# A change to a kernel

A Trainium2 kernel in raw Bass. Each change is traced through the code before it is run; then its result is given, and at the end why.

## The inputs

The reference program's inputs, by name, type and shape:

~~~text
L0_attn_x: float32 [2, 1024, 128]
L0_attn_ln_l_g: float32 [128]
L0_attn_ln_l_b: float32 [128]
L0_attn_ln_g_g: float32 [128]
L0_attn_ln_g_b: float32 [128]
L0_attn_wl_in: float32 [384, 128]
L0_attn_bl_in: float32 [384]
L0_attn_wl_out: float32 [128, 128]
L0_attn_bl_out: float32 [128]
L0_attn_wg_in: float32 [384, 128]
L0_attn_bg_in: float32 [384]
L0_attn_wg_out: float32 [128, 128]
L0_attn_bg_out: float32 [128]
L0_ffn_index_b: int32 [256]
L0_ffn_index_t: int32 [256]
L0_ffn_sw1: float32 [64, 128]
L0_ffn_sb1: float32 [64]
L0_ffn_sw2: float32 [64, 128]
L0_ffn_sb2: float32 [64]
L0_ffn_sw3: float32 [128, 64]
L0_ffn_sb3: float32 [128]
L0_ffn_s_ln_g: float32 [64]
L0_ffn_s_ln_b: float32 [64]
L0_ffn_sg_w: float32 [1, 128]
L0_ffn_sg_b: float32 [1]
L0_ffn_eg_w: float32 [8, 128]
L0_ffn_eg_b: float32 [8]
L0_ffn_exp_bias: float32 [8]
L0_ffn_ew1: float32 [8, 64, 128]
L0_ffn_eb1: float32 [8, 64]
L0_ffn_ew2: float32 [8, 64, 128]
L0_ffn_eb2: float32 [8, 64]
L0_ffn_ew3: float32 [8, 128, 64]
L0_ffn_eb3: float32 [8, 128]
L0_ffn_sel_ln_g: float32 [64]
L0_ffn_sel_ln_b: float32 [64]
L1_attn_w_q: float32 [16, 64, 128]
L1_attn_w_k: float32 [16, 64, 128]
L1_attn_w_v: float32 [16, 64, 128]
L1_attn_w_o: float32 [128, 1024]
L1_ffn_gate_w: float32 [128, 8]
L1_ffn_w1: float32 [8, 128, 512]
L1_ffn_b1: float32 [8, 512]
L1_ffn_w2: float32 [8, 512, 128]
L1_ffn_b2: float32 [8, 128]
L2_attn_ln_w: float32 [2, 128]
L2_attn_ln_b: float32 [2, 128]
L2_attn_Wk: float32 [2, 128, 128]
L2_attn_Wv: float32 [2, 128, 128]
L2_attn_Wr: float32 [2, 128, 128]
L2_attn_Wo: float32 [2, 128, 128]
L2_ffn_wg1: float32 [128, 32]
L2_ffn_bg1: float32 [32]
L2_ffn_wg2: float32 [32, 8]
L2_ffn_w_in: float32 [8, 128, 256]
L2_ffn_w_out: float32 [8, 256, 128]
L3_attn_Wq: float32 [16, 128, 8]
L3_attn_Wk: float32 [16, 128, 8]
L3_attn_Wv: float32 [16, 128, 8]
L3_attn_gn_weight: float32 [128]
L3_attn_gn_bias: float32 [128]
L3_attn_Wout: float32 [128, 128]
L3_ffn_Wg: float32 [128, 8]
L3_ffn_W1: float32 [8, 128, 256]
L3_ffn_b1: float32 [8, 256]
L3_ffn_W2: float32 [8, 256, 128]
L3_ffn_b2: float32 [8, 128]
~~~

## The kernel

This version passes the check below. Parts that the changes do not touch are left out, as marked.

~~~python
from contextlib import ExitStack
import concourse.bass as bass
from concourse import mybir
F32 = mybir.dt.float32
I32 = mybir.dt.int32
BF16 = mybir.dt.bfloat16
ALU = mybir.AluOpType
ACT = mybir.ActivationFunctionType
AX = mybir.AxisListType
P = 128
D = 128
B = 2
T = 1024
NT = B * T // P
TB = T // P
GT = 4
NG = NT // GT
GW = GT * P
# ... lines 19 to 22 left out
        self.eng, self.sem, self.base, self.k, self.turn, self.per = eng, sem, 0, 0, None, 0
# ... lines 24 to 26 left out
        at = self.base + self.k
        self.eng.wait_ge(self.sem, at if self.turn is None else self.turn * self.per + at)
    def loop(self, turn, per, first=0):
# ... lines 30 to 33 left out
class Core:
# ... lines 35 to 40 left out
        self.ident = self.sb("ident", [P, P])
        self.stat = self.sb("stat", [P, NT, 6])
        self.small = self.sb("small", [P, 24, NT])
        self.ps = ctx.enter_context(nc.psum_tensor("ps", [P, 8, 512], F32))
# ... lines 45 to 56 left out
        self.zeros = self.sb("zeros", [P, GW], BF16)
        self.future = self.sb("future", [P, P], BF16)
    def sb(self, name, shape, dt=F32):
        return self.ctx.enter_context(self.nc.sbuf_tensor(name, shape, dt))
# ... lines 61 to 63 left out
        sem, start = self.shared[name]
# ... lines 65 to 68 left out
    def sem(self, name):
        return self.ctx.enter_context(self.nc.semaphore(name))
def carve(area, *shapes):
    at, out = 0, []
# ... lines 73 to 88 left out
    for _ in range(3):
# ... lines 90 to 95 left out
        ins = dve.bn_stats(stat[:, bass.ds(g * (GT * 6) + j * 6, 6)], x[:, bass.ds(g * GW + j * D, D)])
    k.stats_given = True
    return ins
def row_stats(dve, st, src, stat, n, width, sm, inner=False, given=False):
    if not given:
        for i in range(n):
            last = dve.bn_stats(stat[:, i, :], src[:, i, :])
# ... lines 103 to 124 left out
        self.sem, self.start = sem, start
# ... lines 126 to 133 left out
def norm_vector(dve, st, k, s, inner=False, src=None, dst=None):
    src = k.x if src is None else src
    dst = k.xn if dst is None else dst
# ... lines 137 to 139 left out
        ins = dve.tensor_scalar(dst[:, t, :], src[:, t, :], mean[:, t:t + 1], rstd[:, t:t + 1],
                                ALU.subtract, ALU.mult)
# ... lines 142 to 153 left out
def norm_scalar(act, k, s, scale=None, bias=None):
    for g in range(NG):
        act.wait_ge(s.turned.sem, s.turned.at(g + 1))
        dst, src = k.xnT[:, g * GW:(g + 1) * GW], k.ps[:, 6 + g % 2, :]
# ... lines 158 to 162 left out
def front_stats(dve, st, k, g0, g1, inner=False):
    lo, hi = g0 * GT, g1 * GT
    sm = k.small
    for t in range(lo, hi):
        ins = dve.bn_aggr(sm[:, 0:2, t], k.stat[:, t, :])
    st.done(ins)
    mean, var, v, rstd, t, w, r2, both = (sm[:, i, lo:hi] for i in range(8))
# ... lines 170 to 182 left out
        ins = dve.tensor_scalar(k.xn[:, t, :], k.x[:, t, :], mean, rstd, ALU.subtract, ALU.mult)
    ins.then_inc(norm.rows.sem, 1)
def front_turn(pe, k, norm, g, bank=6):
    pe.wait_ge(norm.rows.sem, norm.rows.at(g + 1))
    for j in range(GT):
        ins = pe.transpose(k.ps[:, bank, j * P:(j + 1) * P], k.xn[:, g * GT + j, :], k.ident[:, :])
    ins.then_inc(norm.turned.sem, 1)
def front_out(act, k, norm, g, bank=6, scale=None, bias=None):
    act.wait_ge(norm.turned.sem, norm.turned.at(g + 1))
    dst, src = k.xnT[:, g * GW:(g + 1) * GW], k.ps[:, bank, :]
    if scale is None:
        ins = act.activation(dst, src, ACT.Copy)
    else:
        ins = act.activation(dst, src, ACT.Identity, bias=bias, scale=scale)
# ... lines 197 to 236 left out
def moe_logits(pe, k, s, g0, g1):
# ... lines 238 to 242 left out
    for t in range(g0 * GT, g1 * GT):
        cols = slice(t * P, (t + 1) * P)
        lhs, rhs = (w.glowT[:, cols], w.wg2[:, :]) if s.gate == "gelu" else (k.xnT[:, cols], w.gate[:, :])
        ins = pe.matmul(k.ps[:, 6, t * NE:(t + 1) * NE], lhs, rhs, start=True, stop=True)
    ins.then_inc(s.logits.sem, 1)
def moe_top(dve, st, k, s, g0, g1, batch):
    lo, hi = g0 * GT, g1 * GT
# ... lines 250 to 264 left out
    ins = dve.tensor_tensor(R[:, 4], R[:, 0], wide(m1), ALU.subtract)
# ... lines 266 to 280 left out
def moe_tensor(pe, k, s):
    w, nf, S, nxt = s.w, s.nf, s.units, s.nxt
# ... lines 283 to 295 left out
    for n in range(NG * S):
# ... lines 297 to 303 left out
        for j in range(GT):
            ins = pe.matmul(k.ps[:, 2 + e % 4, j * P:(j + 1) * P], w.h[:, n % 2, j * P:(j + 1) * P],
                            w.w2[:, e, f, :], start=(f == 0 and j == 0), stop=(f == nf - 1),
                            skip_group_check=True)
# ... lines 308 to 335 left out
    w, nf, S, nxt = s.w, s.nf, s.units, s.nxt
# ... lines 337 to 365 left out
    w, nf, S, nxt = s.w, s.nf, s.units, s.nxt
# ... lines 367 to 399 left out
class Causal:
    HEADS, DH = 16, 64
# ... lines 402 to 413 left out
        self.scores = k.sem(f"{n}_scores")
        self.negmax = k.sem(f"{n}_negmax")
# ... lines 416 to 424 left out
        q, kT, v, self.pT, self.p, self.o, self.wb, self.den, self.rden, nm = carve(
            k.arena, (B, T), (B, T), (NT, P), (2, TB, GW), (4, T), (GW,), (3, P), (NT, 2), (NT, 2), (8,))
        self.q, self.kT, self.v = q, kT, v
        self.nm = nm.rearrange("p (u h i) -> p u h i", u=2, h=2)
# ... lines 429 to 448 left out
def causal_tensor(pe, k, s):
# ... lines 450 to 453 left out
        at = b * T + g * GW
# ... lines 455 to 462 left out
    def scores(f, b, u):
        if u == 0:
            pe.wait_ge(s.q_out, 2 * f + 1)
            pe.wait_ge(s.kv_out, 4 * f + 1)
        if u == s.FIRST:
            pe.wait_ge(s.q_out, 2 * f + 2)
            pe.wait_ge(s.kv_out, 4 * f + 2)
        for i, qt, _, width in s.spans(u):
            for c in range(0, width, GW):
                n = min(GW, width - c)
                for h in range(2):
                    rows = slice(64 * h, 64 * h + 64)
                    pe.matmul(k.ps[:, 2 * h + i + c // GW, 0:n], s.q[rows, b, qt * P:(qt + 1) * P],
                              s.kT[rows, b, c:c + n], start=True, stop=c + n < width,
                              tile_position=(64 * h, 0), skip_group_check=True)
        for h in range(2):
            for i, qt, _, width in s.spans(u):
                n = (width - 1) % GW + 1
                ins = pe.matmul(k.ps[:, 2 * h + i + (width - 1) // GW, n - P:n], k.ident_bf[:, :], k.future[:, :],
                                start=False, stop=True, skip_group_check=True)
            ins.then_inc(s.scores, 1)
    def turn(f, u, h, first):
        for i, (_, kt, m, at) in enumerate(s.quads(u)):
# ... lines 486 to 493 left out
    def values(f, b, qts, first=False):
        g = qts[0] // GT
        lo, hi = qts[0] % GT * P, (qts[-1] % GT + 1) * P
        unit = {3: s.FIRST, 5: s.FIRST + 2, 7: U}[qts[-1]]
        pe.wait_ge(s.probsT_a, 2 * (f * U) + 2 * unit)
        pe.wait_ge(s.probsT_v, 2 * (f * U) + 2 * unit)
        if not first:
            pe.wait_ge(s.y_used, f * 4 + 2 * g)
        pe.wait_ge(s.kv_out, f * 4 + (3 + g))
        for kt in range(qts[-1] + 1):
            at = max(lo, (kt - g * GT) * P)
            for h in range(2):
                ins = pe.matmul(k.ps[64 * h:64 * h + 64, 6, at:hi], s.v[:, b * TB + kt, 64 * h:64 * h + 64],
                                s.pT[:, h, kt, at:hi], start=(kt == 0), stop=(kt == qts[-1]),
                                tile_position=(0, 64 * h), skip_group_check=True)
                if kt == qts[-1] and qts[-1] % GT == GT - 1:
                    ins.then_inc(s.o_mm, 1)
# ... lines 511 to 520 left out
    def pair(p, first=False, last=False):
        for b in range(B):
            f, begin, end = p * B + b, first and b == 0, last and b == B - 1
# ... lines 524 to 567 left out
    for bank, (what, g) in enumerate((("q", 0), ("k", 0), ("q", 1), ("k", 1), ("v", 0), ("v", 1))):
# ... lines 569 to 574 left out
    pair(0, first=True)
# ... lines 576 to 580 left out
def causal_scalar(act, k, s):
# ... lines 582 to 586 left out
    def exp(f, b, u, first=False):
# ... lines 588 to 597 left out
        for i, (qt, a, m, _) in enumerate(s.quads(u)):
# ... lines 599 to 608 left out
    def pair(p, first=False, last=False):
        for b in range(B):
            f, begin, end = p * B + b, first and b == 0, last and b == B - 1
# ... lines 612 to 631 left out
    pair(0, first=True)
# ... lines 633 to 636 left out
def causal_vector(dve, st, k, s):
# ... lines 638 to 646 left out
    def negmax(f, u):
# ... lines 648 to 654 left out
        for i, (qt, a, m, _) in enumerate(s.quads(u)):
# ... lines 656 to 670 left out
    def pair(p, first=False, last=False):
        for b in range(B):
            f, begin, end = p * B + b, first and b == 0, last and b == B - 1
# ... lines 674 to 687 left out
    for bank, what, g in ((3, "k", 0), (5, "k", 1), (6, "v", 0), (7, "v", 1)):
# ... lines 689 to 692 left out
    pair(0, first=True)
# ... lines 694 to 702 left out
        ins = token_stats(dve, k, g)
# ... lines 704 to 718 left out
        _, self.h, self.kk, self.r, self.states, self.prod, self.decay = carve(
            k.arena, (k.moe_floats,), (NT, D), (NT * P,), (NT * P,), (NT * P,), (NT * P,), (T,))
# ... lines 721 to 751 left out
def mix_scalar(act, k, s):
    w = s.w
    act.wait_ge(w.loaded, w.loads)
    for i in range(s.LAYERS):
        if i:
            norm_scalar(act, k, s.norms[i], scale=w.ln[:, 0, i:i + 1], bias=w.ln[:, 1, i:i + 1])
        for g in range(NG):
# ... lines 759 to 763 left out
            cols = slice(g * GW, (g + 1) * GW)
            act.activation(s.r[:, cols], k.ps[:, 3 * (g % 2) + 2, :], ACT.Sigmoid)
            act.activation(s.kk[:, cols], k.ps[:, 3 * (g % 2), :], ACT.Copy).then_inc(s.k_out, 1)
def mix_vector(dve, st, k, s):
# ... lines 768 to 771 left out
    for i in range(s.LAYERS):
        if i:
            norm_vector(dve, st, k, s.norms[i], src=s.h)
        for g in range(NG):
            n = i * NG + g
            dve.wait_ge(s.k_out, n + 1)
            cols = slice(g * GW, (g + 1) * GW)
            dve.scalar_tensor_tensor(s.kk[:, cols], s.kk[:, cols], 1.0 - s.DECAY, k.ps[:, 3 * (g % 2) + 1, :],
                                     ALU.mult, ALU.mult).then_inc(s.kv, 1)
            if g % (NG // B) == NG // B - 1:
                b = g // (NG // B)
                cols = slice(b * T, (b + 1) * T)
# ... lines 784 to 788 left out
                dve.tensor_tensor(s.prod[:, cols], s.states[:, cols], s.r[:, cols], ALU.mult).then_inc(s.y, 1)
# ... lines 790 to 799 left out
        ins = token_stats(dve, k, g)
    st.done(ins)
    k.stats_given = False
class Retention:
    DH = 8
    CHUNKS = NT // B
    def __init__(self, k, n, w):
# ... lines 807 to 816 left out
        self.scores = k.sem(f"{n}_scores")
# ... lines 818 to 822 left out
        self.sums = k.sem(f"{n}_sums")
# ... lines 824 to 827 left out
        (self.qm, self.kT, self.qd, self.v, self.kd, self.oT, self.vm, self.S, self.KV, self.gr, self.gs) = carve(
            k.arena, (4, NT * P), (NT * P,), (NT * P,), (NT, P), (NT, P), (NT * P,), (2, 544), (P,), (P,),
            (NG * 6,), (10, B))
        self.pT = [v.rearrange("p t d -> p (t d)").rearrange("p (h l) -> p h l", l=P) for v in (k.acc, k.xn)]
    def half(self, i):
# ... lines 833 to 835 left out
def retention_pool(pool, k, s):
    pool.wait_ge(s.free.sem, s.free.at(NG * NE))
    pool.memset(s.vm[:, :, :], 0.0).then_inc(s.cleared, 1)
def retention_tensor(pe, k, s):
    w = s.w
    pe.wait_ge(w.loaded, w.loads)
    pe.wait_ge(s.free.sem, s.free.at(NG * NE))
    for g in range(NG):
        bank, cols = 4 * (g % 2), slice(g * GW, (g + 1) * GW)
# ... lines 845 to 850 left out
        pe.matmul(k.ps[:, bank, :], w.wq[:, :], k.xnT[:, cols], start=True, stop=True).then_inc(s.q_mm, 1)
        if g >= 2:
            pe.wait_ge(s.k_out, g - 1)
        pe.matmul(k.ps[:, bank + 1, :], w.wk[:, :], k.xnT[:, cols], start=True, stop=True).then_inc(s.k_mm, 1)
        if g >= 2:
            pe.wait_ge(s.kv_out, 2 * (g - 1))
        for at, rhs in ((bank + 2, w.wk), (bank + 3, w.wv)):
# ... lines 858 to 862 left out
    def scores(n):
        pe.wait_ge(s.masked, 4 * (n // GT + 1))
        for half in range(2):
            i = 2 * n + half
            if i == 0:
                pe.wait_ge(s.kv_out, 2 * NG)
            if i >= 3:
                pe.wait_ge(s.decayed, i - 2)
            for j in range(2):
                rows = slice(64 * half + 32 * j, 64 * half + 32 * j + 32)
                pe.matmul(k.ps[:, 2 * (i % 3) + j, :], s.kT[rows, n * P:(n + 1) * P],
                          s.qm[rows, :, n * P:(n + 1) * P], start=True, stop=True,
                          tile_position=(rows.start, 0)).then_inc(s.scores, 1)
# ... lines 876 to 883 stand in the diff
            pe.wait_ge(s.state, s.updates(n))
            pe.matmul(k.ps[:, 6, 0:P], s.S, s.qd[:, n * P:(n + 1) * P], start=True, stop=False,
# ... lines 886 to 891 stand in the diff
            for q in range(4):
                ins = pe.matmul(k.ps[32 * q:32 * q + 32, 6, 0:P],
                                s.vm[:, n % 2, P * m + 32 * q:P * m + 32 * q + 32], s.pT[n % 2][:, 4 * q + m, :],
                                start=(c == 0 and m == 0), stop=(m == 3), tile_position=(0, 32 * q),
                                skip_group_check=True)
                if m == 3:
                    ins.then_inc(s.o_mm, 1)
    for i in range(2):
        pe.wait_ge(s.sums, i + 1)
# ... lines 901 to 909 left out
def retention_scalar(act, k, s):
# ... lines 911 to 919 left out
    def spread(n):
# ... lines 921 to 924 left out
        dst = s.vm[:, n % 2, :].rearrange("p (m x) -> p m x", x=P + 8)[:, :, 0:P]
        act.activation(dst.rearrange("p m (q z) -> p m q z", z=32)[:, :, :, 0:8],
                       s.v[:, n, :].rearrange("p (q m d) -> p m q d", m=4, d=8), ACT.Copy).then_inc(s.vm_out, 1)
    spread(0)
    spread(1)
    for n in range(NT):
        act.wait_ge(s.o_mm, 4 * (n + 1))
        act.activation(s.oT[:, n * P:(n + 1) * P], k.ps[:, 6, 0:P], ACT.Copy).then_inc(s.o_out, 1)
        if n + 2 < NT:
            spread(n + 2)
def retention_vector(dve, st, k, s):
# ... lines 936 to 941 left out
    for g in range(NG):
        bank, cols = 4 * (g % 2), slice(g * GW, (g + 1) * GW)
# ... lines 944 to 956 left out
        dve.tensor_copy(s.v[:, g * GT:(g + 1) * GT, :], tiles(k.ps[:, bank + 3, :])).then_inc(s.kv_out, 1)
# ... lines 958 to 960 left out
    for n in range(NT):
        c = n % s.CHUNKS
        for half in range(2):
            i = 2 * n + half
            dve.wait_ge(s.scores, 2 * i + 2)
# ... lines 966 to 970 left out
        if c < s.CHUNKS - 1:
            dve.wait_ge(s.outer, s.updates(n) + 1)
            if c == 0:
                dve.tensor_tensor(s.S, k.ps[:, 7, 0:P], w.block[:, :], ALU.mult).then_inc(s.state, 1)
# ... lines 975 to 987 left out
    dve.tensor_scalar(mean, dm, 0.25, None, ALU.mult).then_inc(s.sums, 1)
    dve.tensor_reduce(G[:, 6, :], parts[:, :, :, 2], AX.X, ALU.add)
    dve.wait_ge(s.sums, 1)
# ... lines 991 to 999 left out
    dve.tensor_tensor(var, G[:, 6, :], dm, ALU.add).then_inc(s.sums, 1)
# ... lines 1001 to 1015 left out
        ins = token_stats(dve, k, g)
# ... lines 1017 to 1050 left out
        ins = pe.matmul(k.ps[0:NE, 1, 0:D], w.bsel[:, q, :], w.ew3[:, q, :], start=(q == 0), stop=(q == NE // 2 - 1))
# ... lines 1052 to 1097 left out
        ins = pe.matmul(k.ps[:, 4, 0:s.M], k.xn[:, t, :], s.hot[:, t, :], start=(t == 0), stop=(t == NT - 1))
# ... lines 1099 to 1106 left out
        ins = pe.matmul(k.ps[:, 5, m * 9:m * 9 + 9], s.xmT[:, m * P:(m + 1) * P], w.score[:, :],
                        start=True, stop=True)
# ... lines 1109 to 1131 left out
        ins = pe.transpose(k.ps[0:NE, 4, m * P:(m + 1) * P], s.rt[:, 8 + m, 0:NE], k.ident[:, :])
# ... lines 1133 to 1139 left out
        ins = pe.matmul(k.ps[:, 5, m * P:(m + 1) * P], s.cT[0:NE, m * P:(m + 1) * P], w.B3[:, :],
                        start=False, stop=True)
# ... lines 1142 to 1152 left out
def l0moe_scalar(act, k, s):
# ... lines 1154 to 1157 left out
    act.activation(s.xmT, k.ps[:, 4, 0:s.M], ACT.Copy).then_inc(s.xm.sem, 1)
# ... lines 1159 to 1162 left out
    for q in range(2):
        act.wait_ge(s.zT_ps.sem, s.zT_ps.at(q + 1))
        act.activation(s.zTs[:, q * 512:(q + 1) * 512], k.ps[:, 6 + q, :], ACT.Copy).then_inc(s.zT.sem, 1)
# ... lines 1166 to 1169 left out
    for q in range(2):
        act.wait_ge(s.zT_ps.sem, s.zT_ps.at(q + 3))
        act.activation(s.zTs[:, q * 512:(q + 1) * 512], k.ps[:, 6 + q, :], ACT.Copy).then_inc(s.zT.sem, 1)
    act.wait_ge(s.zT_ps.sem, s.zT_ps.at(5))
    act.activation(s.cT[0:NE, :], k.ps[0:NE, 4, 0:s.M], ACT.Copy).then_inc(s.zT.sem, 1)
def l0moe_vector(dve, st, k, s):
# ... lines 1176 to 1203 left out
    def by_e(row, lo=0, n=NE):
# ... lines 1205 to 1227 left out
        ins = dve.tensor_tensor(z, z, R[:, 8 + m, 0:NE].unsqueeze(2).broadcast_to([P, NE, s.H]), ALU.mult)
# ... lines 1229 to 1231 left out
        for odd in range(2):
# ... lines 1233 to 1239 left out
    cols = k.ps[:, :, :].rearrange("p a (b c) -> p a b c", c=256)
    for half in range(2):
# ... lines 1242 to 1245 left out
        dve.wait_ge(s.scattered.sem, s.scattered.at(half + 1))
# ... lines 1247 to 1261 left out
        for g in range(half * (NG // 2), (half + 1) * (NG // 2)):
            ins = token_stats(dve, k, g)
        st.done(ins)
class Full:
    HEADS, DH = 16, 8
# ... lines 1267 to 1276 stand in the diff
        self.qk_mm = k.sem(f"{n}_qk_mm")
        self.q_out = k.sem(f"{n}_q_out")
# ... lines 1279 to 1285 left out
        self.stacked = [k.sem(f"{n}_stacked{i}") for i in range(self.SLOTS)]
        self.vg = k.sem(f"{n}_vg")
        self.biased_q = k.sem(f"{n}_biased_q")
        self.ring_full = k.sem(f"{n}_ring_full")
        self.ring_free = k.sem(f"{n}_ring_free")
        self.negmax = k.sem(f"{n}_negmax")
        self.max_parts = k.sem(f"{n}_max_parts")
        self.scores = k.sem(f"{n}_scores")
        self.probs = k.sem(f"{n}_probs")
# ... lines 1295 to 1301 stand in the diff
        self.fT_mm = k.sem(f"{n}_fT_mm")
        self.fT = k.sem(f"{n}_fT")
        self.y_mm = k.sem(f"{n}_y_mm")
        self.y_used = k.sem(f"{n}_y_used")
        self.biased = k.sem(f"{n}_biased")
# ... lines 1307 to 1313 stand in the diff
        self.r32 = k.acc.rearrange("p t d -> p (t d)")
        self.split = parts.bitcast(BF16).rearrange("p (s i n) -> p s i n", s=2, i=3)
        self.acc = k.acc
        self.dram = [k.nc.dram_tensor(f"{n}_parts_{c}", [3, P, NT * P], BF16, kind="Internal").ap() for c in "qk"]
        self.fTs = self.q32
        self.xl, self.qkv, self.olT, self.ind, vs, self.o = carve(
# ... lines 1320 to 1333 stand in the diff
            sp.wait_ge(s.parts, 2 * b + c + 1)
            sp.dma_start(s.dram[c][:, :, b * T:(b + 1) * T].rearrange("i p n -> p i n"),
                         s.split[:, c, :, b * T:(b + 1) * T]).then_inc(s.stored[b], 16)
    def load(slot, head, b):
        sp.dma_start(s.stack[s.MAX_ROW:s.MAX_ROW + 3, slot, 0, :], s.stack[s.MAX_ROW + 3:s.MAX_ROW + 6, slot, 0, :])\
            .then_inc(s.stacked[slot], 16)
        for i in range(3):
            rows = s.stack[3 * i * s.DH:3 * (i + 1) * s.DH, slot, :, :]
            channels = s.dram[0][i, bass.ds(head * s.DH, s.DH), b * T:(b + 1) * T]
            sp.dma_start(rows[:, 0, :], channels.unsqueeze(0).broadcast_to([3, s.DH, T])).then_inc(s.stacked[slot], 16)
            sp.dma_start(rows[:, 1, :], s.dram[1][:, bass.ds(head * s.DH, s.DH), b * T:(b + 1) * T])\
                .then_inc(s.stacked[slot], 16)
    def max_rows(n, slot):
        sp.wait_ge(s.max_parts, n + 1)
        for i in range(3):
            sp.dma_start(s.stack[s.MAX_ROW + i:s.MAX_ROW + i + 1, slot, 0, :], s.nmT[0:TB, slot % 2, i, :])\
                .then_inc(s.stacked[slot], 16)
    def turn(t, last=False):
        for q in range(s.SLOTS):
            if not (last and q == s.SLOTS - 1):
                max_rows(t * s.SLOTS + (q + 1), (q + 1) % s.SLOTS)
            if not last:
                sp.wait_ge(s.scores, t * (s.SLOTS * TB) + (q + 1) * TB)
# ... lines 1357 to 1369 left out
def full_pool(pool, k, s):
# ... lines 1371 to 1375 left out
    pool.memset(s.stack[64:P, :, :, :], 0.0).then_inc(s.biased, 1)
    pool.wait_ge(s.biased, 2)
    pool.memset(s.stack[s.MAX_ROW:s.MAX_ROW + 3, :, 1, :], 1.0).then_inc(s.zeroed, 1)
# ... lines 1379 to 1384 left out
    def fixed_values(n, head, b, place, first):
        if not first:
            pool.wait_ge(s.values, (n - 1) * (TB // 2))
# ... lines 1388 to 1390 left out
    def max_parts(n, number, place):
        a, b, c = (s.nmT[0:TB, place, i, :] for i in range(3))
        full, r, zero = s.nmf[0:TB, :], s.nmr[0:TB, :], k.zeros[0:TB, 0:P]
        pool.wait_ge(s.ring_free, number + 1)
        own.done(pool.tensor_tensor(a, full, zero, ALU.add))
        own.done(pool.tensor_tensor(r, full, a, ALU.subtract))
        own.done(pool.tensor_tensor(b, r, zero, ALU.add))
        pool.tensor_tensor(c, r, b, ALU.subtract).then_inc(s.max_parts, 1)
        pool.wait_ge(s.max_parts, n + 1)
    def divide(n, head, b):
        pool.wait_ge(s.divisor, n + 1)
        pool.tensor_tensor(s.acc[:, b * TB:(b + 1) * TB, bass.ds(head * s.DH, s.DH)], s.sums[:, :, 0:s.DH],
                           s.rsum[:, :].unsqueeze(2).broadcast_to([P, TB, s.DH]), ALU.mult).then_inc(s.normalized, 1)
        pool.wait_ge(s.normalized, n + 1)
    def turn(t, first=False, last=False):
        for q in range(s.SLOTS):
            n = t * s.SLOTS + q
            begin = first and q == 0
            fixed_values(n, t * (s.SLOTS // B) + q // B, q % B, q % 2, first=first and q < 2)
            if not (last and q == s.SLOTS - 1):
                if q == 0 and not first:
# ... lines 1412 to 1421 stand in the diff
        turn(t)
    own.end(s.TURNS - 1)
    turn(s.TURNS - 1, last=True)
    divide(s.PHASES - 1, s.HEADS - 1, B - 1)
def full_tensor(pe, k, s):
# ... lines 1427 to 1444 left out
    for c in range(3):
        ins = pe.matmul(k.ps[:, 4, 4 * c:4 * c + 4], w.wl[:, c, :], s.xl, start=True, stop=True)
    ins.then_inc(s.local_mm, 1)
    pe.wait_ge(s.local, 1)
    pe.matmul(k.ps[:, 5, 0:8], w.block[:, :], s.loc[:, 0, :], start=True, stop=True).then_inc(s.local_mm, 1)
# ... lines 1450 to 1469 stand in the diff
        if not (first and kt < 2):
            pe.wait_ge(s.probs, n * TB + (kt - 1))
        for h in range(s.QH):
            ins = pe.matmul(k.ps[:, 3 + 2 * (kt % 2) + h, :], s.stack[:, slot, 1, kt * P:(kt + 1) * P],
                            s.stack[:, slot, 0, h * GW:(h + 1) * GW], start=True, stop=True)
        ins.then_inc(s.scores, 1)
# ... lines 1476 to 1496 stand in the diff
            n = t * s.SLOTS + q
# ... lines 1498 to 1526 stand in the diff
    for g in range(NG):
        for j in range(GT):
            ins = pe.transpose(k.ps[:, g, j * P:(j + 1) * P], s.acc[:, g * GT + j, :], k.ident[:, :])
# ... lines 1530 to 1544 left out
def full_scalar(act, k, s):
    w = s.w
    act.wait_ge(w.loaded, w.loads)
    for g in range(NG):
# ... lines 1549 to 1555 left out
        act.activation(k.xnT[:, g * GW:(g + 1) * GW], k.ps[:, 6 + g % 2, :], ACT.Identity,
                       bias=w.cols[:, 1:2], scale=w.cols[:, 0:1]).then_inc(s.norm.ready.sem, 1)
# ... lines 1558 to 1566 left out
        ins = act.activation(s.qkv[:, c, :], k.ps[:, 4, 4 * c:4 * c + 4], ACT.Identity,
                             bias=(w.scaled[:, 1:2], w.cols[:, 8:9], w.cols[:, 9:10])[c],
                             scale=(s.DH ** -0.5, 1.0, 1.0)[c])
# ... lines 1570 to 1572 left out
    def o_copy(n, first=False):
        act.wait_ge(s.values, n * (TB // 2) + TB // 2)
# ... lines 1575 to 1580 stand in the diff
            begin = first and q == 0
# ... lines 1582 to 1587 stand in the diff
                bank = 3 + 2 * (kt % 2)
                act.activation(s.pT[:, kt, :], k.ps[:, bank:bank + 2, :].rearrange("p a b -> p (a b)"), ACT.Exp)\
                    .then_inc(s.probs, 1)
    turn(0, first=True)
# ... lines 1592 to 1597 stand in the diff
            .then_inc(s.fT, 1)
def full_vector(dve, st, k, s):
    w = s.w
    dve.wait_ge(w.loaded, w.loads)
    st.done(dve.tensor_scalar(w.scaled[:, 0:1], w.cols[:, 4:5], s.DH ** -0.5, None, ALU.mult))
    dve.tensor_scalar(w.scaled[:, 1:2], w.cols[:, 7:8], s.DH ** -0.5, None, ALU.mult).then_inc(s.biased_q, 1)
    norm_vector(dve, st, k, s.norm, inner=True)
    for b in range(B):
        for c in range(2):
            cols = slice(b * T, (b + 1) * T)
# ... lines 1608 to 1623 left out
    def by_query(c):
        return s.qkv[:, c, :].rearrange("p (b i) -> p b i", b=B).unsqueeze(3).broadcast_to([P, B, 2, 2])
    def by_key(c):
        return s.qkv[:, c, :].rearrange("p (b i) -> p b i", b=B).unsqueeze(2).broadcast_to([P, B, 2, 2])
    dve.tensor_tensor(bij(0), by_query(0), by_key(1), ALU.mult).then_inc(s.local, 1)
# ... lines 1629 to 1637 left out
    st.done(dve.reciprocal(tot, tot))
    st.done(dve.tensor_tensor(bij(6), bij(3), tot.unsqueeze(3).broadcast_to([P, B, 2, 2]), ALU.mult))
    st.done(dve.tensor_tensor(bij(6), bij(6), by_key(2), ALU.mult))
    st.done(dve.memset(s.olT[:, :, :], 0.0))
# ... lines 1642 to 1673 stand in the diff
            n = t * s.SLOTS + q
# ... lines 1675 to 1702 stand in the diff
        x = k.x[:, g * GT:(g + 1) * GT, :]
        dve.tensor_tensor(x, k.ps[:, 4 + g, :].rearrange("p (j d) -> p j d", d=D), x, ALU.add).then_inc(s.y_used, 1)
        dve.wait_ge(s.y_used, g + 1)
        ins = token_stats(dve, k, g)
    st.done(ins)
class Weights:
# ... lines 1709 to 1712 left out
    def load(self, eng, dst, src):
        eng.dma_start(dst, src).then_inc(self.loaded, 16)
# ... lines 1715 to 1733 left out
def build(nc, ins, out, plan):
    with ExitStack() as ctx:
# ... lines 1736 to 1751 left out
        F0.number, F0.numberc, F0.tokens = k.sb("l0_number", [P, 256]), k.sb("l0_numberc", [P, 2]), k.sb("l0_tokens", [P, NT])
        F0.sw3, F0.ew3, F0.sb_rows, F0.bsel, F0.bmask, F0.ln, F0.tmp, F0.tmpc, ib, it, ibc, itc = carve(
            k.arena, (D,), (4, D), (P,), (4, NE), (4, NE), (4,), (256,), (2,), (256,), (256,), (2,), (2,))
        F0.ib, F0.it, F0.ibc, F0.itc = (v.bitcast(I32) for v in (ib, it, ibc, itc))
# ... lines 1756 to 1761 stand in the diff
            last = stages[-1] if stages else None
            early = NG - 1 if last is not None and last[0] == "moe" else 0
# ... lines 1764 to 1781 left out
        for (kind, s), (_, nxt) in zip(stages, stages[1:]):
# ... lines 1783 to 1787 left out
        block = ctx.enter_context(nc.Block())
        def loads():
            for m, dst in (("sw12", F0.sw12), ("ew12", F0.ew12), ("score", F0.score), ("ew3", F0.ew3), ("B3", F0.B3),
                           ("ln", F0.ln), ("bmask", F0.bmask), ("tokens", F0.tokens), ("ibc", F0.ibc), ("itc", F0.itc)):
                yield F0, dst[:], ins[f"l0_{m}"]
            for half in range(2):
                yield F0, F0.sw3[64 * half:64 * half + 64, :], ins["l0_sw3"]
            for m, dst in (("ub", F0.ub), ("eb12", F0.eb12), ("score_b", F0.score_b), ("exp_b", F0.exp_b),
# ... lines 1796 to 1802 stand in the diff
            yield A2, A2.wo[:, :, :], ins["l2_wo"]
            yield A2, A2.ln[:, :, :], ins["l2_ln"]
            for m, dst in (("wq", A3.wq), ("wk", A3.wk), ("wv", A3.wv), ("wo", A3.wo), ("mask", A3.mask),
                           ("kinv", A3.kinv), ("qdec", A3.qdec), ("kdec", A3.kdec), ("block", A3.block),
# ... lines 1807 to 1824 left out
        for w, _, _ in todo + late:
            w.loads += 16
        @block.sync
        def _(sp):
            for g in range(NG):
                sp.dma_start(k.x[:, g * GT:(g + 1) * GT, :], tiles(ins["x"])[:, g * GT:(g + 1) * GT, :]).then_inc(k.x_in, 16)
            for w, dst, src in todo:
                sp.dma_start(dst, src).then_inc(w.loaded, 16)
# ... lines 1833 to 1839 left out
            for w, dst, src in late:
                sp.dma_start(dst, src).then_inc(w.loaded, 16)
# ... lines 1842 to 1847 left out
        def _(pool):
            pool.memset(k.ident[:, :], 0.0).then_inc(k.consts, 1)
# ... lines 1850 to 1854 left out
            pool.memset(k.zeros[:, :], 0.0).then_inc(k.consts, 1)
# ... lines 1856 to 1872 left out
        def _(pe):
# ... lines 1874 to 1890 left out
        def _(act):
# ... lines 1892 to 1905 left out
        def _(dve):
# ... lines 1907 to 1925 left out
def layout(a):
# ... lines 1927 to 1965 left out
        return np.concatenate([first, second], axis=-1)
# ... lines 1967 to 1982 left out
    for n, v in (("ib", a["L0_ffn_index_b"]), ("it", a["L0_ffn_index_t"])):
        out[f"l0_{n}"] = v[None]
        out[f"l0_{n}c"] = v.reshape(-1, P).T
    for n, w_in, w_out in (("wg", a["L0_attn_wg_in"], a["L0_attn_wg_out"]), ("wl", a["L0_attn_wl_in"], a["L0_attn_wl_out"])):
        out[f"l0a_{n}"] = np.concatenate([w_in, w_out]).reshape(4, D, D).transpose(2, 0, 1)
# ... lines 1988 to 1993 stand in the diff
    return out
PLAN = ("l0ffn", "l0attn", "l0ffn", "l1ffn", "l1attn", "l1ffn", "l2ffn", "l2attn", "l2ffn", "l3ffn", "l3attn", "l3ffn")
def kernel(**inputs):
    import numpy as np
# ... lines 1998 to 2000 left out
    arrays, ins = {}, {}
# ... lines 2002 to 2004 left out
        ins[name] = nc.dram_tensor(f"in_{name}", a.shape, mybir.dt.from_np(a.dtype), kind="ExternalInput").ap()
# ... lines 2006 to 2009 left out
~~~

## The check

Each version is built for the chip and then run in the instruction-level simulator with its race detector on. The run must end, and the outputs must be finite and agree with the reference within bounds. A version can fail by a data race, a semaphore race, a deadlock, NaN or inf, wrong values, a read of memory that it has not written, or a refusal by the build. The simulator fills memory that was never written with NaN and refuses most reads of bytes that still belong to an earlier tile. The race detector takes semaphore waits and drains, with what follows from them, as order. Queue order serves between TensorE's matmuls and transposes, except in the row-tile case below; on another engine it does not order a compute instruction's write after an earlier compute instruction's read, whatever the distance. It also counts as data races, when nothing orders them, two engines on one PSUM bank and 32-partition quadrant, reads included; two matmuls from different row tiles of one tiling mode into one bank and quadrant; and two Pool instructions in which different Q7 cores both read or both write the same 16 partitions, the cores being counted from each operand's start partition. A wait on an engine's compute instruction covers its earlier compute instructions. Most reads of SBUF or PSUM bytes last written under another tensor's name are refused, padding included.

## Change 1, to the kernel above

~~~diff
--- before.py
+++ after.py
@@ -876,8 +876,6 @@
     scores(0)
     for n in range(NT):
         c = n % s.CHUNKS
-        if n + 1 < NT:
-            scores(n + 1)
         if n >= 1:
             pe.wait_ge(s.o_out, n)
         if c:
@@ -886,6 +884,8 @@
                       skip_group_check=True)
         if c < s.CHUNKS - 1:
             pe.matmul(k.ps[:, 7, 0:P], s.kd[:, n, :], s.v[:, n, :], start=True, stop=True).then_inc(s.outer, 1)
+        if n + 1 < NT:
+            scores(n + 1)
         pe.wait_ge(s.vm_out, n + 1)
         pe.wait_ge(s.decayed, 2 * n + 2)
         for m in range(4):
@@ -1267,10 +1267,13 @@
     ROWS = 9 * DH
     MAX_ROW = 96
     QH = T // GW
-    RING, SLOTS, PHASES = 3, 4, HEADS * B
+    SLOTS, PHASES = 4, HEADS * B
     TURNS = PHASES // SLOTS
-    MAXIMA = TB * QH
-    STEP = MAXIMA + 1
+    TURNED = 3
+    GROUPS = [(0, 1), (1, 3), (3, 4), None, (4, 5), (5, 7), (7, 8), (8, 10), (10, 11), (11, 13), (13, 14), (14, 16)]
+    STEP = len(GROUPS)
+    GROUPS_AT = {(0, 0): 0, (0, 1): 1, (1, 0): 2, (2, 0): 4, (2, 1): 5, (3, 0): 6, (3, 1): 7, (4, 0): 8, (5, 0): 9,
+                 (6, 0): 10, (7, 1): 11}
     LOADS, MAX_LOADS = 2 * 3 + 1, 3
     def __init__(self, k, n, w):
         self.norm, self.w, self.n = Norm(k, n), w, n
@@ -1295,7 +1298,7 @@
         self.values = k.sem(f"{n}_values")
         self.o_out = k.sem(f"{n}_o_out")
         self.oT_mm = k.sem(f"{n}_oT_mm")
-        self.oT_used = k.sem(f"{n}_oT_used")
+        self.sums_out = k.sem(f"{n}_sums_out")
         self.divisor = k.sem(f"{n}_divisor")
         self.normalized = k.sem(f"{n}_normalized")
         self.pool_steps = k.sem(f"{n}_pool_steps")
@@ -1307,7 +1310,7 @@
         self.q32, self.k32, parts, stacks, self.loc, nm2, self.nm, self.sums, self.rsum, nmT, self.nmr, self.nmf = carve(
             k.arena, (NT * P,), (NT * P,), (2 * 3 * NT * P // 2,), (self.SLOTS * 2 * T // 2,), (20, 8),
             (2 * TB * self.QH,), (TB,), (TB, self.DH + 1), (TB,), (2 * 3 * P // 2,), (P,), (P,))
-        self.nm2 = nm2.rearrange("p (a t h) -> p a t h", a=2, h=self.QH)
+        self.nm2 = nm2.rearrange("p (a i) -> p a i", a=2)
         self.pT, = carve(k.arena, (TB, T))
         self.stack = stacks.bitcast(BF16).rearrange("p (s c n) -> p s c n", s=self.SLOTS, c=2)
         self.nmT = nmT.bitcast(BF16).rearrange("p (a i q) -> p a i q", a=2, i=3)
@@ -1320,14 +1323,14 @@
             k.xn.rearrange("p t d -> p (t d)"), (4,), (3, 4), (B, P), (P,), (2 * TB * (self.DH + 1),), (GW,))
         self.vs = vs.rearrange("p (a t e) -> p a t e", a=2, e=self.DH + 1)
         self.v = k.xnT.rearrange("p (t d) -> p t d", d=P)
-    def item(self, t, q, i, alone=False):
-        at = (4 if not alone else 0) if i is None else i + (i >= 4 and q != -2)
+    def group(self, t, q, j, alone=False):
         if t is None:
-            number = at + (self.MAXIMA if q == -1 else 0)
-            return number, number % self.RING, number - self.RING + 1
-        place = self.STEP * q + at
-        number = t * (self.STEP * self.SLOTS) + (self.MAXIMA + self.STEP + place)
-        return number, place % self.RING, number - (1 if place < 2 else self.RING - 1)
+            number = j - (q == -2 and j > self.TURNED) + (q == -1) * (self.STEP - 1)
+            return number, number - (0 if q == -2 and j == self.TURNED + 1 else 1)
+        number = 2 * self.STEP - 1 + (t * self.SLOTS + q) * self.STEP + (0 if alone else j)
+        return number, number - (0 if alone else 1)
+    def start(self, t, q):
+        return 2 * self.STEP - 1 + (t * self.SLOTS + q) * self.STEP
 def full_sync(sp, k, s):
     def store(b):
         for c in range(2):
@@ -1412,10 +1415,10 @@
                     pool.wait_ge(s.stacked[s.SLOTS - 1], t * lap)
                 if q:
                     pool.wait_ge(s.stacked[q - 1], t * lap + lap)
-                max_parts(n + 1, s.item(t, q, None, last and q == s.SLOTS - 2)[0], (q + 1) % 2)
+                max_parts(n + 1, s.group(t, q, s.TURNED, last and q == s.SLOTS - 2)[0], (q + 1) % 2)
             if not begin:
                 divide(n - 1, t * (s.SLOTS // B) + (q - 1) // B, (q - 1) % B)
-    max_parts(0, s.item(None, -1, None)[0], 0)
+    max_parts(0, s.group(None, -1, s.TURNED)[0], 0)
     turn(0, first=True)
     with pool.Fori(1, s.TURNS - 1) as t:
         own.loop(t, s.SLOTS * 3, first=1)
@@ -1450,20 +1453,23 @@
     pe.wait_ge(s.v_out, NG)
     pe.wait_ge(s.local, 2)
     lap = 16 * (s.LOADS + s.MAX_LOADS)
-    def by_query(t, q, i, slot, laps):
-        _, bank, free = s.item(t, q, i)
-        qt, half = divmod(i, s.QH)
-        if i == 0:
+    def maxima(t, q, j, slot, laps):
+        _, free = s.group(t, q, j)
+        if j == 0:
             pe.wait_ge(s.stacked[slot], laps * lap + 16 * s.LOADS)
         if not (t is None and free <= 0):
             pe.wait_ge(s.ring_free, free)
-        pe.matmul(k.ps[:, bank, :], s.stack[:, slot, 0, qt * P:(qt + 1) * P],
-                  s.stack[:, slot, 1, half * GW:(half + 1) * GW], start=True, stop=True).then_inc(s.ring_full, 1)
+        lo, hi = s.GROUPS[j]
+        for i in range(lo, hi):
+            qt, half = divmod(i, s.QH)
+            ins = pe.matmul(k.ps[:, 2 if hi - lo == 1 else i - lo, :], s.stack[:, slot, 0, qt * P:(qt + 1) * P],
+                            s.stack[:, slot, 1, half * GW:(half + 1) * GW], start=True, stop=True)
+        ins.then_inc(s.ring_full, 1)
     def turn_max(t, q, n, alone=False):
-        _, bank, free = s.item(t, q, None, alone)
+        _, free = s.group(t, q, s.TURNED, alone)
         pe.wait_ge(s.negmax, n + 1)
         pe.wait_ge(s.ring_free, free)
-        pe.transpose(k.ps[0:TB, bank, 0:P], s.nm, k.ident[:, :]).then_inc(s.ring_full, 1)
+        pe.transpose(k.ps[0:TB, 0, 0:P], s.nm, k.ident[:, :]).then_inc(s.ring_full, 1)
     def by_key(n, kt, slot, laps, first):
         if kt == 0:
             pe.wait_ge(s.stacked[slot], laps * lap + lap)
@@ -1476,21 +1482,23 @@
     def values(n, m, place, first=False):
         if m == 0:
             pe.wait_ge(s.vg, n + 1)
-            if not first:
-                pe.wait_ge(s.oT_used, n)
-            pe.matmul(k.ps[:, 7, :], k.zeros[:, 0:P], k.zeros[:, :], start=True, stop=False, skip_group_check=True)
+            if first:
+                pe.matmul(k.ps[:, 7, :], k.zeros[:, 0:P], k.zeros[:, :], start=True, stop=True)
+            else:
+                pe.wait_ge(s.sums_out, n)
         pe.wait_ge(s.probs, n * TB + (2 * m + 2))
         for h in range(s.QH):
             for odd in range(2):
                 at = 32 * (2 * h + odd)
                 ins = pe.matmul(k.ps[at:at + s.DH + 1, 7, :], s.vs[:, place, 2 * m + odd, :],
-                                s.pT[:, 2 * m + odd, h * GW:(h + 1) * GW], start=False, stop=(m == TB // 2 - 1),
+                                s.pT[:, 2 * m + odd, h * GW:(h + 1) * GW], start=(m == 0), stop=(m == TB // 2 - 1),
                                 tile_position=(0, at), skip_group_check=True)
         ins.then_inc(s.values, 1)
     def by_token(n):
         pe.wait_ge(s.o_out, n + 1)
         for j in range(GT):
-            ins = pe.transpose(k.ps[:, 7, j * P:(j + 1) * P], s.o[:, j * P:(j + 1) * P], k.ident[:, :])
+            ins = pe.matmul(k.ps[:, 7, j * 18:(j + 1) * 18], s.o[:, j * P:(j + 1) * P], w.sel[:, :],
+                            start=True, stop=True)
         ins.then_inc(s.oT_mm, 1)
     def turn(t, first=False, last=False):
         for q in range(s.SLOTS):
@@ -1498,29 +1506,32 @@
             begin = first and q == 0
             more = not (last and q >= s.SLOTS - 2)
             for kt in range(TB):
-                if more:
-                    by_query(t, q, 2 * kt, (q + 2) % s.SLOTS, t + (1 if q >= 2 else 0))
-                by_key(n, kt, q, t, begin)
-                if more:
-                    by_query(t, q, 2 * kt + 1, (q + 2) % s.SLOTS, t + (1 if q >= 2 else 0))
+                for place in range(2):
+                    if more and (kt, place) in s.GROUPS_AT:
+                        maxima(t, q, s.GROUPS_AT[kt, place], (q + 2) % s.SLOTS, t + (1 if q >= 2 else 0))
+                    if place == 0:
+                        by_key(n, kt, q, t, begin)
                 if kt == 1 and not (last and q == s.SLOTS - 1):
                     turn_max(t, q, n + 1, alone=not more)
                 if kt == 1 and not begin:
+                    values(n - 1, 2, (q - 1) % 2)
                     values(n - 1, 3, (q - 1) % 2)
                 if kt == 2 and not begin:
                     by_token(n - 1)
-                if kt in (4, 6, 7):
-                    values(n, (4, 6, 7).index(kt), q % 2, first=begin)
-    for i in range(s.MAXIMA):
-        by_query(None, -2, i, 0, 0)
-    for i in range(s.MAXIMA):
-        by_query(None, -1, i, 1, 0)
-        if i == 3:
-            turn_max(None, -1, 0)
+                if kt == 6:
+                    values(n, 0, q % 2, first=begin)
+                    values(n, 1, q % 2)
+    for q in (-2, -1):
+        for j in range(s.STEP):
+            if j != s.TURNED:
+                maxima(None, q, j, q + 2, 0)
+            elif q == -1:
+                turn_max(None, q, 0)
     turn(0, first=True)
     with pe.Fori(1, s.TURNS - 1) as t:
         turn(t)
     turn(s.TURNS - 1, last=True)
+    values(s.PHASES - 1, 2, 1)
     values(s.PHASES - 1, 3, 1)
     by_token(s.PHASES - 1)
     pe.wait_ge(s.normalized, s.PHASES)
@@ -1575,6 +1586,13 @@
         if not first:
             act.wait_ge(s.oT_mm, n)
         act.activation(s.o, k.ps[:, 7, :], ACT.Copy).then_inc(s.o_out, 1)
+    def sums(n, first=False):
+        act.wait_ge(s.oT_mm, n + 1)
+        if not first:
+            act.wait_ge(s.normalized, n)
+        act.activation(s.sums[:, :, :].rearrange("p (h j) e -> p j h e", h=s.QH),
+                       k.ps[:, 7, 0:18 * GT].rearrange("p (j h e) -> p j h e", h=s.QH, e=s.DH + 1), ACT.Copy)\
+            .then_inc(s.sums_out, 1)
     def turn(t, first=False):
         for q in range(s.SLOTS):
             n = t * s.SLOTS + q
@@ -1582,6 +1600,8 @@
             for kt in range(TB):
                 if kt == 2 and not begin:
                     o_copy(n - 1, first=first and q == 1)
+                if kt == 4 and not begin:
+                    sums(n - 1, first=first and q == 1)
                 act.wait_ge(s.scores, n * TB + (kt + 1))
                 if not begin:
                     act.wait_ge(s.values, n * (TB // 2) + (kt // 2 + 1 - TB // 2))
@@ -1592,6 +1612,7 @@
     with act.Fori(1, s.TURNS) as t:
         turn(t)
     o_copy(s.PHASES - 1)
+    sums(s.PHASES - 1)
     for g in range(NG):
         act.wait_ge(s.fT_mm, g + 1)
         act.activation(s.fTs[:, g * GW:(g + 1) * GW], k.ps[:, g, :], ACT.Identity, bias=w.cols[:, 6:7])\
@@ -1642,32 +1663,26 @@
     st.done(dve.memset(s.ind[0:1, :], 0.0))
     dve.memset(s.ind[0:1, 0:2], 1.0)
     dve.tensor_reduce(s.olT[:, :, 0:2], bij(6), AX.X, ALU.add).then_inc(s.local, 1)
-    def piece(t, q, i, place):
-        number, bank, _ = s.item(t, q, i)
-        qt, half = divmod(i, s.QH)
-        dve.wait_ge(s.ring_full, number + 1)
-        dve.tensor_reduce(s.nm2[:, place, qt, half:half + 1], k.ps[:, bank, :], AX.X, ALU.max, negate=True)\
-            .then_inc(s.ring_free, 1)
+    def maxima(t, q, j, place):
+        lo, hi = s.GROUPS[j]
+        dve.wait_ge(s.ring_full, s.group(t, q, j)[0] + 1)
+        dve.tensor_reduce(s.nm2[:, place, lo:hi], k.ps[:, 2:3, :] if hi - lo == 1 else k.ps[:, 0:2, :],
+                          AX.X, ALU.max, negate=True).then_inc(s.ring_free, 1)
     def both_halves(done, turned, place):
         dve.wait_ge(s.ring_free, done)
         if turned is not None:
             dve.wait_ge(s.ring_full, turned)
-        dve.tensor_reduce(s.nm, s.nm2[:, place, :, :], AX.X, ALU.min).then_inc(s.negmax, 1)
+        dve.tensor_reduce(s.nm, s.nm2[:, place, :].rearrange("p (t h) -> p t h", h=s.QH), AX.X, ALU.min).then_inc(s.negmax, 1)
     def max_out(t, q, n, alone=False):
-        number, bank, _ = s.item(t, q, None, alone)
-        dve.wait_ge(s.ring_full, number + 1)
+        dve.wait_ge(s.ring_full, s.group(t, q, s.TURNED, alone)[0] + 1)
         if t is not None:
             dve.wait_ge(s.max_parts, n)
             dve.wait_ge(s.negmax, n + 1)
-        dve.tensor_copy(s.nmf[0:TB, :], k.ps[0:TB, bank, 0:P]).then_inc(s.ring_free, 1)
-    def sums(n, first=False):
-        dve.wait_ge(s.oT_mm, n + 1)
+        dve.tensor_copy(s.nmf[0:TB, :], k.ps[0:TB, 0, 0:P]).then_inc(s.ring_free, 1)
+    def divisors(n, first=False):
+        dve.wait_ge(s.sums_out, n + 1)
         if not first:
             dve.wait_ge(s.normalized, n)
-        dve.tensor_reduce(s.sums[:, :, :].rearrange("p (h j) e -> p j h e", h=s.QH),
-                          k.ps[:, 7, :].rearrange("p (j h o z) -> p j h z o", j=GT, h=s.QH, o=2)[:, :, :, 0:s.DH + 1, :],
-                          AX.X, ALU.add).then_inc(s.oT_used, 1)
-        dve.wait_ge(s.oT_used, n + 1)
         dve.reciprocal(s.rsum[:, :], s.sums[:, :, s.DH]).then_inc(s.divisor, 1)
     def turn(t, first=False, last=False):
         for q in range(s.SLOTS):
@@ -1675,28 +1690,28 @@
             begin = first and q == 0
             more = not (last and q >= s.SLOTS - 2)
             if not (last and q == s.SLOTS - 1):
-                start, _, _ = s.item(t, q, 0)
-                both_halves(start, start - 12, (q + 1) % 2)
+                both_halves(s.start(t, q), s.start(t, q) - (s.STEP - s.TURNED - 1), (q + 1) % 2)
             for kt in range(TB):
-                if kt == 3 and not begin:
-                    sums(n - 1, first=first and q == 1)
-                if more:
-                    piece(t, q, 2 * kt, q % 2)
-                    piece(t, q, 2 * kt + 1, q % 2)
+                if kt == 4 and not begin:
+                    divisors(n - 1, first=first and q == 1)
+                for place in range(2):
+                    if more and (kt, place) in s.GROUPS_AT:
+                        maxima(t, q, s.GROUPS_AT[kt, place], q % 2)
                 if kt == 1 and not (last and q == s.SLOTS - 1):
                     max_out(t, q, n + 1, alone=not more)
-    for i in range(s.MAXIMA):
-        piece(None, -2, i, 0)
-    both_halves(s.MAXIMA, None, 0)
-    for i in range(s.MAXIMA):
-        piece(None, -1, i, 1)
-        if i == 3:
-            max_out(None, -1, 0)
+    for q in (-2, -1):
+        for j in range(s.STEP):
+            if j != s.TURNED:
+                maxima(None, q, j, q + 2)
+            elif q == -1:
+                max_out(None, q, 0)
+        if q == -2:
+            both_halves(s.STEP - 1, None, 0)
     turn(0, first=True)
     with dve.Fori(1, s.TURNS - 1) as t:
         turn(t)
     turn(s.TURNS - 1, last=True)
-    sums(s.PHASES - 1)
+    divisors(s.PHASES - 1)
     dve.wait_ge(s.biased, 1)
     for g in range(NG):
         dve.wait_ge(s.y_mm, g + 1)
@@ -1756,6 +1771,7 @@
         F0.prep, F0.prep_mm = k.sem("l0_prep"), k.sem("l0_prep_mm")
         A0 = Weights(k, "l0a")
         A0.wg, A0.wl, A0.cols = k.sb("l0a_wg", [P, 4, P]), k.sb("l0a_wl", [P, 4, P]), k.sb("l0a_cols", [P, 10])
+        A0.sel = k.sb("l0a_sel", [P, 18])
         A0.block, A0.bo, A0.blo, A0.scaled = k.sb("l0a_block", [P, P]), k.sb("l0a_bo", [P, D]), k.sb("l0a_blo", [1, D]), k.sb("l0a_scaled", [P, 2])
         stages = []
         for n, name in enumerate(plan):
@@ -1796,7 +1812,8 @@
                            ("b3", F0.b3), ("ib", F0.ib), ("it", F0.it)):
                 row = ins[f"l0_{m}"]
                 yield F0, dst[:], row.broadcast_to([P, row.shape[1]])
-            for m, dst in (("wg", A0.wg), ("wl", A0.wl), ("cols", A0.cols), ("block", A0.block), ("blo", A0.blo)):
+            for m, dst in (("wg", A0.wg), ("wl", A0.wl), ("cols", A0.cols), ("block", A0.block), ("blo", A0.blo),
+                           ("sel", A0.sel)):
                 yield A0, dst[:], ins[f"l0a_{m}"]
             yield A0, A0.bo[:], ins["l0a_bo"].broadcast_to([P, D])
             yield A2, A2.kvr[:, :, :, :], ins["l2_kvr"]
@@ -1988,6 +2005,11 @@
     out["l0a_cols"] = np.stack([a["L0_attn_ln_g_g"], a["L0_attn_ln_g_b"], a["L0_attn_ln_l_g"], a["L0_attn_ln_l_b"],
                                 *a["L0_attn_bg_in"].reshape(3, D), *a["L0_attn_bl_in"].reshape(3, D)], axis=1)
     out["l0a_block"] = out["l3_block"]
+    columns = 9 * (np.arange(4) // 2)[:, None] + np.arange(9)[None, :]
+    out["l0a_sel"] = np.zeros((4, 32, 18), np.float32)
+    for quarter in range(4):
+        out["l0a_sel"][quarter, np.arange(9), columns[quarter]] = 1.0
+    out["l0a_sel"] = out["l0a_sel"].reshape(P, 18)
     out["l0a_bo"], out["l0a_blo"] = a["L0_attn_bg_out"][None], a["L0_attn_bl_out"][None]
     out["l1_gate"], out["l3_gate"] = a["L1_ffn_gate_w"], a["L3_ffn_Wg"]
     out["l2_wg1"], out["l2_wg2"], out["l2_bg1"] = a["L2_ffn_wg1"], a["L2_ffn_wg2"], a["L2_ffn_bg1"][:, None]
~~~

### Trace

1. The diff, in order.
- Retention PE: `scores(n + 1)` moves below the `s.S` matmul (bank 6) and the outer matmul (bank 7).
- Full constants: `GROUPS`, `TURNED=3`, `STEP=12`, `GROUPS_AT`; `item` becomes `group` and `start`.
- Semaphore `oT_used` becomes `sums_out`; `nm2` is viewed as [P, 2, 16].
- Pool: new numbers in its `ring_free` wait.
- PE: `maxima` on bank 2 or banks 0-1, turn on bank 0; `values` uses start flags on bank 7 and moves in the loop; `by_token` becomes a matmul with `w.sel`.
- ACT: new `sums`, reading bank 7 and writing `s.sums`.
- DVE: grouped reductions; `divisors` replaces `sums`.
- Weights: `A0.sel` [P, 18], its load and its layout.

2. Retention. Can the moved scores stop the queue? At n=0 PE issues outer 0, then `scores(1)`, i=2 and 3; i=3 waits decayed 1, from DVE half 0 of tile 0, which needs only `scores(0)`. At n=1 the state wait is met by DVE after outer 0, already issued. `scores(n+1)` waits decayed 2n and 2n+1, fed by `scores(n-1)` and `scores(n)`. `o_out` n comes from ACT after `o_mm` 4n, issued in trip n-1. Did the move drop a covering wait for `kd` or `qd` of tile n? `scores(n)` already precedes trip n with masked and `kv_out` waits. The `pT[n%2]` rewrite for n+2 follows scores of n+2, issued in trip n+1 after trip n's value matmuls. Bank 6's open group sees only banks 0-5 in between. Closed.

3. Ring numbers. Groups cover (0,1),(1,3),(3,4),(4,5),(5,7),(7,8),(8,10),(10,11),(11,13),(13,14),(14,16): sixteen items once each. Singles take bank 2, pairs banks 0-1, the turn bank 0. The sequence alternates strictly: j=0 single, 1 pair, 2 single, 3 turn, 4 single, 5 pair, through 11 pair, then single again. Thus item N shares banks with N-2, and `ring_free >= N-1` means N-2 was read.
Prologue q=-2 has no turn, so j=2 and j=4 both use bank 2; j=4 has number 3 and free 3, so item 2 is read. j=5 is number 4, free 3, and needs only item 1. q=-1 starts at 11, free 10, so item 9 (j=10, bank 2) is read; its turn is 14, its last 22. `start(0,0)` is 23. Alone case, last turn q=2: number is start, the preceding item is pair j=11 on bank 0, and free equals number, so that item is read too. Closed.

4. Order of issue against numbers. PE: kt=0 has j 0, 1; kt=1 has j 2 then turn; kt=2 has 4, 5; kt=3 has 6, 7; kt=4: 8; 5: 9; 6: 10; 7: 11. DVE follows the same order and waits `ring_full` number+1. Pool waits `ring_free` for the turn's number+1 with the same `alone` condition. The counts agree.

5. `nm2` and `nm` on DVE, where queue order does not cover a write after a read. `both_halves` reads place (q+1)%2 and raises negmax; that place is rewritten in turn q+1. Between them `max_out` waits `negmax` n+2. In the prologue place 0 is rewritten in turn 0 after `max_out(None,-1,0)`, whose `ring_full` 15 follows PE's negmax wait of 1. `nm` is rewritten after `ring_full >= start-8`: the former turn is start-9, at t=0, q=0 14 with wait 15. The read of `nm2` waits `ring_free >= start`, which covers all earlier reductions; the prologue waits 11. Shapes: [P,2,512] reduces to [P,2], [P,1,512] to [P,1]. Closed.

6. Values on bank 7. Does one start clear another's partial sum? The outputs start at partitions 0, 32, 64, 96 with 9 rows: four different quadrants. The Trainium skill's PSUM page puts the clear at bank × quadrants written, so each `m==0` start touches its own. m=1..3 accumulate. Are rows 9-31 of a quadrant defined for `o_copy`? The first phase writes zeros across [128,512]; later phases leave old `by_token` outputs in columns 0-71 there, finite, and zeros elsewhere. `sel` has zero rows for them, so they add 0.

7. Selection arithmetic. Partition 32·(2h+odd)+e maps to column 9h+e, so odd and even halves add. Each of four matmuls writes 18 columns, 72 in all, inside the bank. Its `o` operand is K=128, M=128, and `sel` is [128,18]. ACT's view (j h e) goes to sums index 4h+j, which is token tile h·GT+j. The ACT operands are legal: fp32 PSUM read, SBUF write.

8. Bank 7 order. `o_copy` waits values 4n+4; `by_token` waits `o_out` n+1; `sums` waits `oT_mm` n+1; `values(n,0)` waits `sums_out` n, so PE never meets an ACT read. ACT overwriting `s.sums` waits normalized n, raised by Pool after divisor, which follows DVE's reciprocal; both old readers are covered. Pool's read follows divisor, which follows `sums_out`. DVE no longer touches bank 7.

9. Can these waits cycle? Phase n: PE issues the previous phase's values 2 and 3 at kt=1, needing only old exps. ACT at kt=0 needs values 4n-3, issued at kt=6 of n-1; at kt=4 it needs 4n-1, issued at kt=1. `by_token` at kt=2 needs `o_copy`, which ACT reaches after exp 0 and 1; those scores are issued already. ACT's `sums` at kt=4 needs normalized n-1, from DVE's kt=4 in the preceding phase, not this one. DVE blocked at kt=4 has freed through j=7, so PE reaches kt=2. PE at kt=6 needs `sums_out` n, before exp 4 on ACT, while `by_key(6)` already waited for exp 4. `vg` comes from Pool's earlier work. No cycle is found, and the last phase issues m=2, 3, token, copy and sums in the same order.

10. Tail. Output transposes use banks 0-3 and the output matmuls later 4-7, after `normalized` 32, which descends from the last `sums_out` and DVE's ring reads. The ring's last read precedes `divisors` on DVE. `sel` is loaded under A0, its count rising through `todo + late`. The PE wait on `w.loaded` for this stage stands in omitted lines; `wl` needs it as well. Growth is 72 bytes per partition. `sums_out` replaces a semaphore one for one.

11. Forecast. No fault stands. The riskiest new access is the start matmul into bank 7 over the region ACT has just read; `pe.wait_ge(s.sums_out, n)` closes it, with the per-quadrant clear protecting the four sums. Expected to pass.

Verdict before the run: it passes the check (chance of passing: 88 in 100).

### Result

The version passed the check. It also gave the right result on a Trainium2 chip.

## Why change 1 passed

A near version failed with a data race:

~~~text
PsumBankConflict: PSUM bank conflict (core 0): DVE READ(ps) and the earlier Activation READ(ps) both use PSUM bank 7, partitions 0-31, and nothing orders them: the earlier instruction is Activation instruction #47 and engine DVE is only synchronized with Activation instructions through #44.
Prior Instruction I-8977 : ACT Activation wait:S[s1_oT_mm]>=1 out=[dt.float32@arena_set+14536:[[19840, 128], [9, 4], [36, 2], [1, 9]]] in=[dt.float32@ps_set+3584:[[4096, 128], [1, 72]], 0, 1, 0] func=ActivationFunctionType.Copy  update:S[s1_sums_out]++1
[cut]
~~~

From that version to this one:

~~~diff
--- before.py
+++ after.py
@@ -1402,5 +1402,4 @@
         pool.wait_ge(s.max_parts, n + 1)
     def divide(n, head, b):
-        pool.wait_ge(s.sums_out, n + 1)
         pool.wait_ge(s.divisor, n + 1)
         pool.tensor_tensor(s.acc[:, b * TB:(b + 1) * TB, bass.ds(head * s.DH, s.DH)], s.sums[:, :, 0:s.DH],
@@ -1488,5 +1487,4 @@
             else:
                 pe.wait_ge(s.sums_out, n)
-                pe.wait_ge(s.divisor, n)
         pe.wait_ge(s.probs, n * TB + (2 * m + 2))
         for h in range(s.QH):
@@ -1683,10 +1681,8 @@
         dve.tensor_copy(s.nmf[0:TB, :], k.ps[0:TB, 0, 0:P]).then_inc(s.ring_free, 1)
     def divisors(n, first=False):
-        dve.wait_ge(s.oT_mm, n + 1)
+        dve.wait_ge(s.sums_out, n + 1)
         if not first:
             dve.wait_ge(s.normalized, n)
-        dve.reciprocal(s.rsum[:, :].rearrange("p (h j) -> p j h", h=s.QH),
-                       k.ps[:, 7, 0:18 * GT].rearrange("p (j h e) -> p j h e", h=s.QH, e=s.DH + 1)[:, :, :, s.DH])\
-            .then_inc(s.divisor, 1)
+        dve.reciprocal(s.rsum[:, :], s.sums[:, :, s.DH]).then_inc(s.divisor, 1)
     def turn(t, first=False, last=False):
         for q in range(s.SLOTS):
~~~

The easiest place to break is PSUM bank 7 after `by_token`. The new ACT `sums` reads columns 0 to 71 there. If DVE also read the divisor columns from that bank, two engines would meet on one bank and quadrant.

In this version `divisors` begins with `dve.wait_ge(s.sums_out, n + 1)` and computes `dve.reciprocal(s.rsum[:, :], s.sums[:, :, s.DH])`. It therefore reads SBUF, after the ACT copy that wrote it. Within the phases bank 7 then has only PE and ACT as users, and `pe.wait_ge(s.sums_out, n)` holds the next start matmuls until the copy is done.

The near version waited for `dve.wait_ge(s.oT_mm, n + 1)`, not for `sums_out`, and took the reciprocal from `k.ps[:, 7, 0:18 * GT]`. The ACT copy waits for the same semaphore, so nothing ordered the two reads. The message names a DVE READ and an Activation READ of bank 7; the Activation instruction waits `s1_oT_mm` and raises `s1_sums_out`.

The rule, that two engines may not use one bank and quadrant unordered, reads included, comes from the check, the message and the Trainium skill's PSUM page, which records read against read as a collision on trn2. The near version on a chip: not run.

The trace in hindsight. The forecast was right. Step 8 decided it: "DVE no longer touches bank 7", with the `sums_out` waits on PE and DVE. The quoted sentence holds for the phases alone: in the output stage DVE still reads `k.ps[:, 4 + g, :]`, which is bank 7 at g=3.

Step 2 is false in "Bank 6's open group sees only banks 0-5 in between": the outer matmul into `k.ps[:, 7, 0:P]` also stands between the `s.S` matmul and the value matmuls. It is another bank, so the group is not touched.

Step 3 is false in "Thus item N shares banks with N-2, and `ring_free >= N-1` means N-2 was read": at q=-2, j=4 (number 3) shares bank 2 with j=2 (number 2), which is N-1. The same step's own free of 3 covers it. The alone turn likewise follows pair j=11 at N-1, with free equal to its number.

Step 10 rested on left-out lines for the `w.loaded` wait and for the output stage. The pass settles the doubts over that wait, the cycle in step 9 and the bank 7 start flags; the chip run agrees on the values.

To carry over. When a PSUM evacuation moves to another engine, list every remaining reader of that bank and check that a semaphore orders each pair of engines, reads against reads included.
